# A change to a kernel

A Trainium2 kernel in raw Bass. Each change is traced through the code before it is run; then its result is given, and at the end why.

## The reference

~~~python
import numpy as np
import jax
import jax.numpy as jnp
def _softmax(x, axis=-1):
    return jax.nn.softmax(x, axis=axis)
def _gelu(x):
    return jax.nn.gelu(x, approximate=True)
def _silu(x):
    return jax.nn.silu(x)
def _sigmoid(x):
    return jax.nn.sigmoid(x)
def _layernorm(x, axis=-1, eps=1e-05):
    m = jnp.mean(x, axis=axis, keepdims=True)
    v = jnp.var(x, axis=axis, keepdims=True)
    return (x - m) / jnp.sqrt(v + eps)
def _scatter_add(tgt, idx, src, axis=0):
    return tgt.at[idx].add(src)
def _segment_sum(src, seg, n):
    return jax.ops.segment_sum(src, seg, n)
kernel_name = 'mk_cond_resid_d2_seqx_r2_4a87ed'
def setup_inputs(seed: int=0):
    np.random.seed(seed)
    _w = jnp.asarray
    def _rec_inputs():
        import jax
        import jax.numpy as jnp
        _rk = jax.random.key(seed)
        x = -0.000125 + 0.9999 * jax.random.normal(jax.random.fold_in(_rk, 1), (4, 1024, 512), jnp.float32)
        _lenS = 1024 - jax.random.randint(jax.random.fold_in(_rk, 7), (4,), 0, max(1, 1024 // 4) + 1, jnp.int32)
        _lenS2 = 1024 - jax.random.randint(jax.random.fold_in(_rk, 8), (4,), 0, max(1, 1024 // 4) + 1, jnp.int32)
        cond_1024 = 0.00513981 + 1.0024 * jax.random.normal(jax.random.fold_in(_rk, 11), (4, 512), jnp.float32)
        return (x, cond_1024)
    x, cond_1024 = _rec_inputs()
    def _L0_cond_setup():
        import jax, jax.numpy as jnp
        import numpy as np
        IN_FEATURES = 512
        OUT_FEATURES = 512
        BATCH = 32
        SEQ = 512
        EPS = 1e-08
        key = jax.random.key(seed)
        k1, k2, k3 = jax.random.split(key, 3)
        Efou = jax.random.normal(k1, (BATCH, SEQ, IN_FEATURES), dtype=jnp.float32)
        y = jax.random.normal(k2, (BATCH, IN_FEATURES), dtype=jnp.float32)
        weight = jax.random.normal(k3, (IN_FEATURES, OUT_FEATURES), dtype=jnp.float32)
        return {'Efou': Efou, 'y': y, 'weight': weight}
    _L0_cond_all = _L0_cond_setup()
    _L0_cond_in = {k: v for k, v in _L0_cond_all.items() if k in ('weight',)}
    del _L0_cond_all
    def _L1_cond_setup():
        import jax, jax.numpy as jnp
        import numpy as np
        D, HS, HE, E, K = (512, 1024, 512, 8, 2)
        B, T = (4, 512)
        N_SHARED = 1
        key = jax.random.key(seed)
        ks = jax.random.split(key, 9)
        g = lambda k, shape, s: jax.random.normal(k, shape, jnp.float32) * s
        return {'x': g(ks[0], (B, T, D), 1.0), 't_emb': g(ks[1], (B, D), 1.0), 'router_W': g(ks[2], (2 * D, E), 0.01), 'router_bias': jnp.zeros((E,), jnp.float32), 'w1': g(ks[3], (D, HS), 0.02), 'w3': g(ks[4], (D, HS), 0.02), 'w2': g(ks[5], (HS, D), 0.02), 'W1e': g(ks[6], (E, D, HE), 0.02), 'W2e': g(ks[7], (E, HE, D), 0.02)}
    _L1_cond_all = _L1_cond_setup()
    _L1_cond_in = {k: v for k, v in _L1_cond_all.items() if k in ('router_W', 'router_bias', 'w1', 'w3', 'w2', 'W1e', 'W2e')}
    del _L1_cond_all
    return {'x': x, 'cond_1024': cond_1024, 'L0_cond_weight': _L0_cond_in['weight'], 'L1_cond_router_W': _L1_cond_in['router_W'], 'L1_cond_router_bias': _L1_cond_in['router_bias'], 'L1_cond_w1': _L1_cond_in['w1'], 'L1_cond_w3': _L1_cond_in['w3'], 'L1_cond_w2': _L1_cond_in['w2'], 'L1_cond_W1e': _L1_cond_in['W1e'], 'L1_cond_W2e': _L1_cond_in['W2e']}
def reference(x, cond_1024, L0_cond_weight, L1_cond_router_W, L1_cond_router_bias, L1_cond_w1, L1_cond_w3, L1_cond_w2, L1_cond_W1e, L1_cond_W2e):
    import jax
    import jax.numpy as jnp
    def _L0_cond_ref(Efou, y, weight):
        import jax, jax.numpy as jnp
        import numpy as np
        IN_FEATURES = 512
        OUT_FEATURES = 512
        BATCH = 32
        SEQ = 512
        EPS = 1e-08
        scale = 1.0 / np.sqrt(np.float32(weight.shape[0]))
        ys = y * scale
        d = jax.lax.rsqrt(jnp.einsum('bi,io->bo', ys * ys, weight * weight) + EPS)
        out = jnp.einsum('bsi,io->bso', Efou * ys[:, None, :], weight) * d[:, None, :]
        return out
    def _L1_cond_ref(x, t_emb, router_W, router_bias, w1, w3, w2, W1e, W2e):
        import jax, jax.numpy as jnp
        import numpy as np
        D, HS, HE, E, K = (512, 1024, 512, 8, 2)
        B, T = (4, 512)
        N_SHARED = 1
        Bb, Tt, C = x.shape
        xf = x.reshape(-1, C)
        tf = jnp.broadcast_to(t_emb[:, None, :], (Bb, Tt, C)).reshape(-1, C)
        N = xf.shape[0]
        shared = jax.nn.silu(xf @ w1) * (xf @ w3) @ w2
        s = jax.nn.sigmoid((jnp.concatenate([xf, tf], axis=-1) @ router_W).astype(jnp.float32))
        sel_scores = s + router_bias
        _, topk_idx = jax.lax.top_k(sel_scores, K)
        s_sel = jnp.take_along_axis(s, topk_idx, axis=1)
        denom = s_sel.sum(axis=1, keepdims=True)
        gates = jnp.where(denom > 1e-09, s_sel / (denom + 1e-09), 1.0 / K).astype(x.dtype)
        combine = jnp.zeros((N, E), x.dtype).at[jnp.arange(N)[:, None], topk_idx].add(gates)
        h = jax.nn.gelu(jnp.einsum('nc,ech->enh', xf, W1e), approximate=False)
        y = jnp.einsum('enh,ehc->enc', h, W2e)
        routed = jnp.einsum('ne,enc->nc', combine, y)
        return ((shared + routed) / (N_SHARED + K)).reshape(Bb, Tt, C)
    x = x + _L0_cond_ref(x, cond_1024, L0_cond_weight)
    x = x + _L1_cond_ref(x, cond_1024, L1_cond_router_W, L1_cond_router_bias, L1_cond_w1, L1_cond_w3, L1_cond_w2, L1_cond_W1e, L1_cond_W2e)
    return x
_drawn_inputs = setup_inputs
def setup_inputs(seed=0):
    import zlib
    import numpy as np
    out = dict(_drawn_inputs(seed))
    spreads = {'L1_cond_router_bias': (0.0, 0.769)}
    factors = {'L1_cond_router_W': 19.985}
    for name, (base, spread) in spreads.items():
        noise = np.random.default_rng([zlib.crc32(name.encode()), seed]).standard_normal(out[name].shape)
        drawn = base * np.exp(spread * noise) if base else spread * noise
        out[name] = jnp.asarray(drawn.astype(out[name].dtype))
    for name, factor in factors.items():
        out[name] = (out[name] * factor).astype(out[name].dtype)
    return out
~~~

## The kernel

This version passes the check below. Parts that the changes do not touch are left out, as marked.

~~~python
import numpy as np
import concourse.bass as bass
from concourse import mybir
from concourse.alu_op_type import AluOpType as ALU
from contextlib import ExitStack
FP32 = mybir.dt.float32
FP32R = mybir.dt.float32r
INT32 = mybir.dt.int32
ACT = mybir.ActivationFunctionType
AX = mybir.AxisListType
P = 128
BATCH, SEQ, D = 4, 1024, 512
TOK = BATCH * SEQ
DC = D // P
HS = 1024
HC = HS // P
HE = 512
E = 8
K = 2
BLK = 512
NBLK = TOK // BLK
SUB = BLK // P
NT = TOK // P
RING = 4
TILES = K * TOK // P + E - 1
PAIR = 2
PADDED = -(-TILES // PAIR) * PAIR
SLOTS = PADDED * P
TURNS = TILES // RING
PADROWS = P
EPS = 1e-8
THIRD = 1.0 / 3.0
PIECE = 1024
HALF = DC * D
EP = E * 2 * HALF // PIECE
WRING = 4
HRING = 2 * WRING
KIB = 1024
C_ID, C_TRI, C_ONE, C_THR, C_REV, C_TIX, C_END = 0, 128, 256, 384, 416, 424, 424 + TILES
def piece_at(n, hc):
# ... lines 41 to 47 left out
def shared_moe_kernel(nc, xT, w0, condT, router_w, router_b, shared_w, expert_w, consts, tokid, padslots, padrows, out):
    ctx = ExitStack()
    with ctx:
        base = -(-nc.sbuf_base // 128) * 128
        def sb(name, shape, dt, kib):
            return nc.alloc_sbuf_tensor_at(name, [P] + shape, dt, offset=base + int(kib * KIB))
        def sem(name):
            return ctx.enter_context(nc.semaphore(name))
# ... lines 56 to 66 left out
        xh = sb("xh", [2, DC, BLK], FP32R, 128)
        xl = sb("xl", [2, DC, BLK], FP32R, 112)
        xg = sb("xg", [RING, D], FP32, 144)
        xgth = sb("xgth", [2, DC, P], FP32R, 152)
        xgtl = sb("xgtl", [2, DC, P], FP32R, 156)
        hid = sb("hid", [2, HE], FP32, 128)
        hidth = sb("hidth", [2, DC, P], FP32R, 132)
        hidtl = sb("hidtl", [2, DC, P], FP32R, 136)
        ys = sb("ys", [RING, D], FP32, 176)
        xs = sb("xs", [2, PAIR, D], FP32, 192)
        x1tok = sb("x1tok", [2, SUB, D], FP32, 160)
        w0sq = sb("w0sq", [DC, D], FP32, 160)
        xres = sb("xres", [SUB, D], FP32, 160)
        outst = sb("outst", [SUB, D], FP32, 168)
        idrw = sb("idrw", [DC, P + E], FP32, 176)
        condp = sb("condp", [DC, BATCH, E], FP32, 179)
        logp = sb("logp", [NT, DC, E], FP32, 180)
        gh = sb("gh", [2, BLK], FP32R, 176)
        gl = sb("gl", [2, BLK], FP32R, 180)
        w0s = sb("w0s", [DC, D], FP32, 184)
        sil = sb("sil", [2, BLK], FP32, 184)
        gm = sb("gm", [2, BLK], FP32, 188)
        wraw = sb("wraw", [2, 1024], FP32, 192)
        rt = sb("rt", [8, NT * E], FP32, 192)
        at = [200.0]
        def small(name, shape, dt=FP32):
            n = 1
            for s in shape:
                n *= s
            t = sb(name, shape, dt, at[0])
            at[0] += -(-n * 4 // 32) * 32 / KIB
            assert base + at[0] * KIB <= nc.sbuf_usable_end
            return t
        cst = small("cst", [C_END])
# ... lines 101 to 105 left out
        modsq = small("modsq", [DC, BATCH])
        dvar = small("dvar", [DC, BATCH])
        dtmp = small("dtmp", [DC, BATCH])
        dsc = small("dsc", [DC, BATCH])
        rconst = small("rconst", [BATCH, E])
        score = small("score", [NT, E])
        tid = small("tid", [NT], INT32)
        rec = small("rec", [K, NT, 2], INT32)
        sadr = small("sadr", [K, NT], INT32)
        slot = small("slot", [PADDED, 2], INT32)
        turn_of = small("turn_of", [TILES], INT32)
        place_of = small("place_of", [TILES], INT32)
        loads = small("loads", [3, E], INT32)
        o8 = small("o8", [8, E])
        e8 = small("e8", [6, E])
        s32 = small("s32", [8, NT])
        pairs = [ctx.enter_context(nc.psum_tensor(f"banks{2 * i}", [P, 2, 512], FP32)) for i in range(4)]
        bank = [pairs[i // 2][:, i % 2, :] for i in range(8)]
        lin_ps, tok_ps, misc_ps = bank[0:2], pairs[1:3], bank[6]
        a_ps, b_ps, o_ps = bank[0:2], bank[2:4], bank[4:8]
        rank_ps = bank[0]
        xt_ps, h_ps, ht_ps, y_ps = bank[0:2], bank[2:4], bank[4:6], bank[6:8]
        def chunks(s):
            return tok_ps[s % 2][:, :, 0:2 * (P + E)].rearrange("p b (c n) -> p b c n", c=2)
        x1t_d = nc.dram_tensor("x1t_d", [NBLK, P, DC, BLK], FP32)
        x1_d = nc.dram_tensor("x1_d", [TOK + PADROWS, D], FP32)
        xs_d = nc.dram_tensor("xs_d", [SLOTS, D], FP32)
        we_d = nc.dram_tensor("we_d", [EP, P, 2, PIECE], FP32R)
        slots_d = nc.dram_tensor("slots_d", [SLOTS, 2], INT32)
        small_in = sem("small_in")
        cond_in = sem("cond_in")
        w0_in = [sem(f"w0_in{k}") for k in range(2)]
        pads_in = sem("pads_in")
        xin_in = [sem(f"xin_in{j}") for j in range(2)]
        wraw_in = [sem(f"wraw_in{j}") for j in range(2)]
        xh_ready, xl_ready = sem("xh_ready"), sem("xl_ready")
        wmh_ready, wml_ready = sem("wmh_ready"), sem("wml_ready")
        prep = sem("prep")
# ... lines 144 to 151 left out
        w_high, w_split = sem("w_high"), sem("w_split")
        logit_done, score_done = sem("logit_done"), sem("score_done")
        ab_done, sil_done = sem("ab_done"), sem("sil_done")
        gm_done = sem("gm_done")
        gh_ready, gl_ready = sem("gh_ready"), sem("gl_ready")
        down_done, o_done = sem("down_done"), sem("o_done")
        xres_in, out_stored = sem("xres_in"), sem("out_stored")
        step = sem("step")
        mask_done, rank_mm, rank_done = sem("mask_done"), sem("rank_mm"), sem("rank_done")
        sadr_done, listed, slots_in, tables_done = sem("sadr_done"), sem("listed"), sem("slots_in"), sem("tables_done")
        er_in = [sem(f"er_in{j}") for j in range(2)]
        eh_ready, el_ready = sem("eh_ready"), sem("el_ready")
        ehl_out = [sem(f"ehl_out{j}") for j in range(2)]
        we_in = [sem(f"we_in{i}") for i in range(HRING)]
        weights_in = sem("weights_in")
        rows_in = [sem(f"rows_in{j}") for j in range(2)]
        staged = [sem(f"staged{j}") for j in range(2)]
        xg_in = [sem(f"xg_in{j}") for j in range(2)]
        tx_done, th_done, mm1_done, mm2_done = sem("tx_done"), sem("th_done"), sem("mm1_done"), sem("mm2_done")
        xgth_done, hidth_done = sem("xgth_done"), sem("hidth_done")
        xgt_done, hid_done, hidt_done = sem("xgt_done"), sem("hid_done"), sem("hidt_done")
        ys_done = sem("ys_done")
        added = sem("added")
        block = ctx.enter_context(nc.Block())
        @block.sync
        def _(sp):
# ... lines 178 to 183 left out
                sp.dma_start(w0s[:, :, k * D // 2:(k + 1) * D // 2], w0[:, :, k * D // 2:(k + 1) * D // 2]).then_inc(w0_in[k], 16)
            sp.dma_start(rw[:, :, :], router_w).then_inc(small_in, 16)
            sp.dma_start(xin[:, 0], xT[0]).then_inc(xin_in[0], 16)
            sp.dma_start(cst[:, :], consts).then_inc(small_in, 16)
            sp.dma_start(rb[:, :], router_b).then_inc(small_in, 16)
            sp.dma_start(tid[:, :], tokid).then_inc(small_in, 16)
            sp.dma_start(xin[:, 1], xT[1]).then_inc(xin_in[1], 16)
            for j in range(2):
                sp.dma_start(wraw[:, j, :], shared_w[j]).then_inc(wraw_in[j], 16)
            sp.dma_start(slots_d[:, :].rearrange("(p t) c -> p (t c)", p=P), padslots).then_inc(pads_in, 16)
            sp.dma_start(x1_d[TOK:TOK + PADROWS, :], padrows).then_inc(pads_in, 16)
            sp.dma_start(out[TOK:TOK + PADROWS, :], padrows).then_inc(pads_in, 16)
            for n in range(NBLK):
                j = n % 2
                sp.wait_ge(xh_ready, 4 * n + 4)
                sp.wait_ge(x1t_done, 4 * n + 4 + 2)
                if n < NBLK - 2:
                    sp.dma_start(xin[:, j], xT[n + 2]).then_inc(xin_in[j], 16)
                else:
                    sp.wait_ge(x1t_out[j], 16 + 16)
# ... lines 204 to 215 left out
            def load_res(n):
                sp.wait_ge(o_done, 4 * n)
                sp.dma_start(xres[:, :, :], x1_d[bass.ds(n * BLK, BLK), :].rearrange("(s p) d -> p s d", p=P)).then_inc(xres_in, 16)
            def store_out(n):
                sp.wait_ge(o_done, 4 * n + 4)
                sp.dma_start(out[bass.ds(n * BLK, BLK), :].rearrange("(s p) d -> p s d", p=P), outst[:, :, :]).then_inc(out_stored, 16)
            def load_x1t(n, j):
                sp.wait_ge(xh_ready, 4 * (NBLK + n + 1))
                sp.wait_ge(xl_ready, 4 * (NBLK + n + 1))
                sp.dma_start(xin[:, j], x1t_d[bass.ds(n + 2, 1)].rearrange("a p c t -> p (a c) t")).then_inc(xin_in[j], 16)
            def move_piece(n, hc):
                q, _, half, j = piece_at(n, hc)
                if q + 1 < EP:
                    sp.wait_ge(ehl_out[1 - j], 16 * half + 16)
                    sp.dma_start(eraw[:, 1 - j, 1], expert_w[q + 1]).then_inc(er_in[1 - j], 16)
                sp.wait_ge(el_ready, q + 1)
                sp.dma_start(we_d[q].rearrange("p s n -> p (s n)").bitcast(FP32), ehl[:, j].bitcast(FP32)).then_inc(ehl_out[j], 16)
# ... lines 233 to 242 left out
            def table(row_, r, most):
                return sp.value_load(loads[0:1, row_, r:r + 1], min_val=0, max_val=most)
            def load_weight(i, e, place):
                sp.dma_start(we[:, place, i % 2].rearrange("p a h s c n -> p (a h) (s c n)").bitcast(FP32),
                             we_d[bass.ds(e * 4 + i % 2 * 2, 2)].rearrange("h p s n -> p h (s n)").bitcast(FP32)).then_inc(we_in[i % HRING], 16)
            def weight_loaded(i):
                sp.wait_ge(we_in[i % HRING], 16 * (i // HRING) + 16)
                sp.sem_inc(weights_in, 1)
            sp.wait_ge(tables_done, 3)
            first = [table(0, r, E - 1) for r in range(WRING)]
            for j in range(2):
                sp.wait_ge(ehl_out[j], 16 * EP // 2 + 16)
            load_weight(0, first[0], slice(0, 1))
            for n in (NBLK - 2, NBLK - 1):
                store_out(n - 1)
                load_res(n)
            weight_loaded(0)
            sp.wait_ge(ab_done, HC * NBLK)
            load_weight(1, first[0], slice(0, 1))
            store_out(NBLK - 1)
            weight_loaded(1)
            for i in range(2, HRING):
                load_weight(i, first[i // 2], slice(i // 2, i // 2 + 1))
                weight_loaded(i)
            for r in range(WRING, E):
                e, place, over = table(0, r, E - 1), table(1, r, WRING - 1), table(2, r, TILES)
                sp.wait_ge(mm2_done, over + 1)
                for i in (2 * r, 2 * r + 1):
                    load_weight(i, e, bass.ds(place, 1))
                    weight_loaded(i)
            sp.wait_ge(pads_in, 48)
            sp.wait_ge(out_stored, 16 * NBLK)
            sp.wait_ge(added, 16 * TILES)
        @block.tensor
        def _(pe):
            pe.sem_inc(lin_done, 1)
            pe.sem_inc(tok_done, 5)
            pe.sem_inc(mm2_done, 1)
            for o in range(DC):
                if o % 2 == 0:
# ... lines 283 to 287 left out
            def condition_logits():
                pe.wait_ge(prep, 5)
                pe.wait_ge(small_in, 64)
                for c in range(DC):
                    last = pe.matmul(misc_ps[:, 16:16 + BATCH * E], ones, condp[:, c].rearrange("p b e -> p (b e)"),
                                     start=(c == 0), stop=(c == DC - 1))
                last.then_inc(misc_done, 1)
# ... lines 295 to 348 left out
            def shared_block(n, j):
                for hc in range(HC):
                    up(n, hc, j)
                    if hc:
                        down(n, hc - 1)
                    else:
                        down(n - 1, HC - 1)
# ... lines 356 to 364 left out
            for hc in range(HC):
                if hc == 5:
                    pe.wait_ge(mask_done, 1)
                    pe.wait_ge(gm_done, HC + 4 + 1 + 2)
                    pe.matmul(rank_ps[:, 0:NT * E], tri, rt[:, 4, :], start=True, stop=True)
                    pe.matmul(rank_ps[:, NT * E:2 * NT * E], ones, rt[:, 4, :], start=True, stop=True).then_inc(rank_mm, 1)
                if hc == 6:
                    pe.wait_ge(rank_done, 1)
# ... lines 373 to 377 left out
            with pe.Fori(1, NBLK // 2) as h:
                for j in range(2):
                    shared_block(2 * h + j, j)
            def transpose_x(t, k, turn):
                if k % PAIR == 0:
                    pe.wait_ge(xg_in[k // PAIR % 2], 16 * turn + 16)
                pe.wait_ge(xgt_done, t + 1)
                for c in range(DC):
                    last = pe.transpose(xt_ps[k % 2][:, c * P:(c + 1) * P], xg[:, k % RING, c * P:(c + 1) * P], ident)
                last.then_inc(tx_done, 1)
            def transpose_h(t, k):
                pe.wait_ge(hid_done, t + 1 + 2)
                pe.wait_ge(hidt_done, t + 1)
                for c in range(DC):
                    last = pe.transpose(ht_ps[k % 2][:, c * P:(c + 1) * P], hid[:, k % 2, c * P:(c + 1) * P], ident)
                last.then_inc(th_done, 1)
            def product(ps, high, low, place, m):
                for c in range(DC):
                    w_hi, w_lo = (we[:, bass.ds(place, 1), m, c // 2, part, c % 2, :].rearrange("p a n -> p (a n)") for part in range(2))
                    pe.matmul(ps, high[:, c, :], w_hi, start=(c == 0), stop=False)
                    pe.matmul(ps, high[:, c, :], w_lo, start=False, stop=False)
                    last = pe.matmul(ps, low[:, c, :], w_hi, start=False, stop=(c == DC - 1))
                return last
            def expert_of(t):
                return (pe.value_load(turn_of[0:1, bass.ds(t, 1)], min_val=0, max_val=E - 1),
                        pe.value_load(place_of[0:1, bass.ds(t, 1)], min_val=0, max_val=WRING - 1))
            def matmul1(t, k):
                turn, place = expert_of(t)
                pe.wait_ge(weights_in, 2 * turn + 1)
                pe.wait_ge(xgt_done, t + 1 + 2)
                pe.wait_ge(hid_done, t + 1)
                product(h_ps[k % 2][:, :], xgth[:, k % 2], xgtl[:, k % 2], place, 0).then_inc(mm1_done, 1)
            def matmul2(t, k):
                turn, place = expert_of(t)
                pe.wait_ge(weights_in, 2 * turn + 2)
                pe.wait_ge(hidt_done, t + 1 + 2)
                pe.wait_ge(ys_done, t + 1)
                product(y_ps[k % 2][:, :], hidth[:, k % 2], hidtl[:, k % 2], place, 1).then_inc(mm2_done, 1)
            pe.wait_ge(tables_done, 3)
            pe.wait_ge(gm_done, HC * NBLK - 1 + 2)
            transpose_x(0, 0, 0)
# ... lines 419 to 439 left out
        def _(act):
            act.sem_inc(x1_done, 2)
            act.sem_inc(hid_done, 2)
            def x_high(j, c):
                act.activation(xh[:, j, c, :], xin[:, j, c, :], ACT.Copy).then_inc(xh_ready, 1)
            def weight_high(b):
                if b > 1:
                    act.wait_ge(lin_done, 2 * DC * (b - 1) + 1)
                for c in range(DC):
                    act.activation(wmh[:, b % 2, c, :], w0s[:, c, :], ACT.Copy,
                                   scale=mod[:, c, b:b + 1]).then_inc(wmh_ready, 1)
            def by_token(n, turn, j):
                act.wait_ge(x1_out[j], 16 * turn + 16)
                for s in range(SUB):
                    act.wait_ge(tok_done, 4 * n + s + 1 + 5)
# ... lines 455 to 458 left out
                act.wait_ge(x1_done, SUB * n + SUB + 2)
                act.dma_start(x1_d[bass.ds(n * BLK, BLK), :].rearrange("(s p) d -> p s d", p=P), x1tok[:, j]).then_inc(x1_out[j], 16)
            for k in range(2):
                act.wait_ge(w0_in[k], 16)
# ... lines 463 to 481 left out
            def w2_high(g):
                act.wait_ge(wraw_in[g % 2], 16 * ((HC + g) // 2) + 16)
                act.wait_ge(lin_done, DC * NBLK + 1)
                act.activation(w2h[:, 2 * g:2 * g + 2, :].rearrange("p b n -> p (b n)"), wraw[:, g % 2, :],
                               ACT.Copy).then_inc(w_high, 1)
# ... lines 487 to 489 left out
            def gate(n, hc):
                act.wait_ge(ab_done, HC * n + hc + 1)
                act.activation(sil[:, hc % 2, :], a_ps[hc % 2][:, :], ACT.Silu).then_inc(sil_done, 1)
            def hidden_high(n, hc):
                act.wait_ge(gm_done, HC * n + hc + 1 + 2)
                act.activation(gh[:, hc % 2, :], gm[:, hc % 2, :], ACT.Copy).then_inc(gh_ready, 1)
            def next_high(n, hc, j, turn):
                if hc == 2:
                    act.wait_ge(xin_in[(j + 1) % 2], 16 * turn + 16)
                    act.wait_ge(ab_done, HC * n)
                if 2 <= hc < 2 + DC:
                    x_high((j + 1) % 2, hc - 2)
            def piece_high(n, hc):
                if piece_at(n, hc):
                    _, half, _, j = piece_at(n, hc)
                    act.wait_ge(er_in[j], 16 * half + 16)
                    act.activation(ehl[:, j, 0], eraw[:, j, 1], ACT.Copy).then_inc(eh_ready, 1)
            def block_steps(n, j, turn, pieces=True):
                for hc in range(HC):
                    gate(n, hc)
                    if turn is not None:
                        next_high(n, hc, j, turn)
                    hidden_high(n, hc)
                    if pieces:
                        piece_high(n, hc)
# ... lines 515 to 519 left out
                    w2_high(1 + hc // 2)
                piece_high(0, hc)
            block_steps(1, 1, NBLK // 2 + 1)
            with act.Fori(1, NBLK // 2 - 1) as h:
                block_steps(2 * h, 0, NBLK // 2 + h)
                block_steps(2 * h + 1, 1, NBLK // 2 + h + 1)
            block_steps(NBLK - 2, 0, NBLK - 1, False)
            def load_rows(t, k, turn):
                j = k // PAIR % 2
                act.wait_ge(staged[j], 16 * turn + 16)
                act.dma_start(xg[:, k % RING:k % RING + PAIR, :],
                              xs_d[bass.ds(t * P, PAIR * P), :].rearrange("(t p) d -> p t d", p=P)).then_inc(xg_in[j], 16)
            act.wait_ge(xl_ready, DC * 2 * NBLK)
            load_rows(0, 0, 0)
            load_rows(PAIR, PAIR, 0)
            block_steps(NBLK - 1, 1, None, False)
            def take_x(t, k):
                act.wait_ge(tx_done, t + 1)
                act.activation(xgth[:, k % 2].rearrange("p c n -> p (c n)"), xt_ps[k % 2][:, :], ACT.Copy).then_inc(xgth_done, 1)
            def experts_step(t, k, turn, more=True, rows=True):
                act.wait_ge(mm1_done, t + 1)
                act.activation(hid[:, k % 2, :], h_ps[k % 2][:, :], ACT.Gelu).then_inc(hid_done, 1)
                if more:
# ... lines 543 to 554 left out
        def _(dve):
            steps = [0]
            def then(ins):
                steps[0] += 1
                ins.then_inc(step, 1)
                dve.wait_ge(step, steps[0])
# ... lines 561 to 565 left out
            dve.wait_ge(cond_in, 16)
            dve.tensor_scalar(mod[:, :, :], cnd[:, :, :], float(np.float32(1.0) / np.sqrt(np.float32(D))), None, ALU.mult).then_inc(prep, 1)
            dve.wait_ge(prep, 1)
            dve.tensor_tensor(modsq[:, :, :], mod[:, :, :], mod[:, :, :], ALU.mult).then_inc(prep, 1)
            for k in range(2):
                half = slice(k * D // 2, (k + 1) * D // 2)
                dve.wait_ge(w0_in[k], 16)
                dve.tensor_tensor(w0sq[:, :, half], w0s[:, :, half], w0s[:, :, half], ALU.mult).then_inc(prep, 1)
            def x_low(m, j, c):
                dve.wait_ge(xh_ready, DC * m + c + 1)
                dve.tensor_tensor(xl[:, j, c, :], xin[:, j, c, :], xh[:, j, c, :].bitcast(FP32), ALU.subtract).then_inc(xl_ready, 1)
            def weight_low(b, c):
                dve.wait_ge(wmh_ready, DC * b + c + 1)
                dve.scalar_tensor_tensor(wml[:, b % 2, c, :], w0s[:, c, :], mod[:, c, b:b + 1],
                                         wmh[:, b % 2, c, :].bitcast(FP32), ALU.mult, ALU.subtract).then_inc(wml_ready, 1)
            for c in range(DC):
                weight_low(0, c)
# ... lines 583 to 585 left out
            dve.tensor_tensor(condp[:, :, :, :], cnd[:, :, :].unsqueeze(3).to_broadcast([P, DC, BATCH, E]),
                              rw[:, DC:2 * DC, :].unsqueeze(2).to_broadcast([P, DC, BATCH, E]), ALU.mult).then_inc(prep, 1)
            dve.wait_ge(misc_done, 1)
            dve.tensor_scalar(dvar[:, :, :].rearrange("p c b -> p (c b)"), misc_ps[:, 0:DC * BATCH], EPS, None,
# ... lines 590 to 598 left out
            for n in range(NBLK):
                j = n % 2
                for o in range(DC):
# ... lines 602 to 606 left out
                    dve.scalar_tensor_tensor(x1t[:, j, o, :], lin_ps[o % 2][:, :], dsc[:, o, n // 2:n // 2 + 1],
                                             xin[:, j, o, :], ALU.mult, ALU.add).then_inc(x1t_done, 1)
                    if j == 0 and n + 2 < NBLK:
                        weight_low(n // 2 + 1, o)
# ... lines 611 to 613 left out
                w_hi = w13h[:, n].rearrange("p m c n -> p (m c n)").bitcast(FP32)
                dve.tensor_tensor(w13l[:, n].rearrange("p m c n -> p (m c n)"), wraw[:, j, :], w_hi, ALU.subtract).then_inc(w_split, 1)
            def w2_low(g):
                dve.wait_ge(w_high, HC + g + 1)
                dve.tensor_tensor(w2l[:, 2 * g:2 * g + 2, :].rearrange("p b n -> p (b n)"), wraw[:, g % 2, :],
                                  w2h[:, 2 * g:2 * g + 2, :].rearrange("p b n -> p (b n)").bitcast(FP32),
                                  ALU.subtract).then_inc(w_split, 1)
            w2_low(0)
            dve.wait_ge(misc_done, 2)
# ... lines 623 to 626 left out
            dve.tensor_tensor(score[:, :, :].rearrange("p (b t) e -> p b t e", b=BATCH),
                              score[:, :, :].rearrange("p (b t) e -> p b t e", b=BATCH),
                              rconst[:, :, :].unsqueeze(2).to_broadcast([P, BATCH, NT // BATCH, E]), ALU.add).then_inc(logit_done, 1)
            def product(n, hc):
                dve.wait_ge(sil_done, HC * n + hc + 1)
                dve.tensor_tensor(gm[:, hc % 2, :], sil[:, hc % 2, :], b_ps[hc % 2][:, :], ALU.mult).then_inc(gm_done, 1)
            def hidden_low(n, hc):
                dve.wait_ge(gh_ready, HC * n + hc + 1)
                dve.tensor_tensor(gl[:, hc % 2, :], gm[:, hc % 2, :], gh[:, hc % 2, :].bitcast(FP32), ALU.subtract).then_inc(gl_ready, 1)
            def output(n):
                dve.wait_ge(down_done, HC * (n + 1))
                dve.wait_ge(xres_in, 16 * (n + 1))
                dve.wait_ge(out_stored, 16 * n)
                for s in range(SUB):
                    dve.scalar_tensor_tensor(outst[:, s, :], o_ps[s][:, :], THIRD, xres[:, s, :], ALU.mult, ALU.add).then_inc(o_done, 1)
            def block_step(n, hc, j, more):
                product(n, hc)
                if more and 2 <= hc < 2 + DC:
                    x_low(NBLK + n + 1, (j + 1) % 2, hc - 2)
                hidden_low(n, hc)
            def row(r, shape=(NT, E), dt=None):
                v = rt[:, r, :] if dt is None else rt[:, r, :].bitcast(dt)
                return v.rearrange("p (a b) -> p a b", b=shape[1])
            def per_tile(v):
                return v.unsqueeze(2).to_broadcast([P, NT, E])
            def per_expert(v):
                return v.unsqueeze(1).to_broadcast([P, NT, E])
            SEL, KEY, CHOICE, MASK = 0, 1, (2, 3), 4
# ... lines 655 to 677 left out
            WITHIN, TOTAL, PING, PONG, POS = 0, 1, 5, 6, 7
            def scan_tiles():
                src = TOTAL
                for d, dst in ((1, PING), (2, PONG), (4, PING), (8, PONG), (16, PING)):
                    dve.tensor_copy(row(dst)[:, 0:d, :], row(src)[:, 0:d, :])
                    then(dve.tensor_tensor(row(dst)[:, d:NT, :], row(src)[:, d:NT, :], row(src)[:, 0:NT - d, :], ALU.add))
                    src = dst
            def first_slots():
                count = row(PING)[:, NT - 1, :]
                then(dve.tensor_tensor(row(PONG, (E, NT)), count.unsqueeze(2).to_broadcast([P, E, NT]),
                                       cst[:, C_THR:C_THR + NT].unsqueeze(1).to_broadcast([P, E, NT]), ALU.is_gt))
                then(dve.tensor_reduce(e8[:, 0, :], row(PONG, (E, NT)), AX.X, ALU.add))
                src = 0
                for d, dst in ((1, 1), (2, 2), (4, 1)):
                    dve.tensor_copy(e8[:, dst, 0:d], e8[:, src, 0:d])
                    then(dve.tensor_tensor(e8[:, dst, d:E], e8[:, src, d:E], e8[:, src, 0:E - d], ALU.add))
                    src = dst
                then(dve.tensor_tensor(e8[:, 3, :], e8[:, 1, :], e8[:, 0, :], ALU.subtract))
                then(dve.tensor_scalar(e8[:, 4, :], e8[:, 3, :], float(P), None, ALU.mult))
                then(dve.tensor_tensor(row(POS), row(PING), row(TOTAL), ALU.subtract))
                then(dve.tensor_tensor(row(POS), row(POS), row(WITHIN), ALU.add))
                then(dve.tensor_tensor(row(POS), row(POS), per_expert(e8[:, 4, :]), ALU.add))
            def slot_rows():
                for k in range(K):
                    pos = s32[:, 3, :].bitcast(INT32)
                    tile_, part = s32[:, 4, :].bitcast(INT32), s32[:, 5, :].bitcast(INT32)
                    then(dve.tensor_tensor(row(PONG), row(CHOICE[k]), row(POS), ALU.mult))
                    then(dve.tensor_reduce(s32[:, 0, :], row(PONG), AX.X, ALU.add))
                    then(dve.tensor_copy(pos, s32[:, 0, :]))
                    then(dve.tensor_single_scalar(tile_, pos, 7, ALU.logical_shift_right))
                    then(dve.tensor_single_scalar(part, pos, P - 1, ALU.bitwise_and))
                    dve.scalar_tensor_tensor(sadr[:, k, :], part, float(PADDED), tile_, ALU.mult, ALU.add).then_inc(sadr_done, 1)
            def turns():
                some, upto, place, last, turn = (o8[:, r, :] for r in (0, 1, 2, 3, 4))
                index = cst[:, C_TIX:C_TIX + E]
                then(dve.tensor_scalar(some, e8[:, 0, :], 0.5, None, ALU.is_gt))
                src = 0
                for d, dst in ((1, 2), (2, 3), (4, 1)):
                    dve.tensor_copy(o8[:, dst, 0:d], o8[:, src, 0:d])
                    then(dve.tensor_tensor(o8[:, dst, d:E], o8[:, src, d:E], o8[:, src, 0:E - d], ALU.add))
                    src = dst
                used = o8[:, 1, E - 1:E]
                then(dve.tensor_tensor(turn, index, upto, ALU.subtract))
                then(dve.tensor_scalar(turn, turn, used, None, ALU.add))
                then(dve.scalar_tensor_tensor(last, upto, -1.0, turn, ALU.add, ALU.subtract))
                then(dve.tensor_tensor(last, last, some, ALU.mult))
                then(dve.tensor_tensor(turn, turn, last, ALU.add))
                then(dve.tensor_scalar(last, index, used, None, ALU.min))
                then(dve.tensor_scalar(place, last, float(WRING), float(-WRING), ALU.is_ge, ALU.mult))
                then(dve.tensor_tensor(place, place, last, ALU.add))
                dve.tensor_copy(loads[:, 1, :], place)
                match = rt[:, PING, 0:E * E].rearrange("p (a b) -> p a b", b=E)
                def pick(row_, wanted, values):
                    then(dve.tensor_tensor(match, turn.unsqueeze(1).to_broadcast([P, E, E]),
                                           wanted.unsqueeze(2).to_broadcast([P, E, E]), ALU.is_equal))
                    then(dve.tensor_tensor(match, match, values.unsqueeze(1).to_broadcast([P, E, E]), ALU.mult))
                    then(dve.tensor_reduce(o8[:, 5, :], match, AX.X, ALU.add))
                    return dve.tensor_copy(loads[:, row_, :], o8[:, 5, :])
                then(pick(0, last, index))
                then(dve.tensor_scalar(last, last, float(-WRING), None, ALU.add))
                pick(2, last, e8[:, 1, :]).then_inc(tables_done, 1)
            def tile_tables():
                then(dve.tensor_scalar(o8[:, 7, :], o8[:, 0, :], -2.0 * TILES, 2.0 * TILES, ALU.mult, ALU.add))
                then(dve.tensor_tensor(o8[:, 7, :], o8[:, 7, :], e8[:, 1, :], ALU.add))
                then(dve.tensor_scalar(o8[:, 6, :], o8[:, 1, :], -1.0, None, ALU.add))
                cmp_ = rt[0:1, PING:PING + 3, :].rearrange("p a b -> p (a b)")[:, 0:TILES * E].rearrange("p (t e) -> p t e", e=E)
                then(dve.tensor_tensor(cmp_, o8[0:1, 7, :].unsqueeze(1).to_broadcast([1, TILES, E]),
                                       cst[0:1, C_TIX:C_TIX + TILES].unsqueeze(2).to_broadcast([1, TILES, E]), ALU.is_le))
                turn, place = rt[0:1, WITHIN, 0:TILES], rt[0:1, TOTAL, 0:TILES]
                then(dve.tensor_reduce(turn, cmp_, AX.X, ALU.add))
                then(dve.tensor_scalar(turn, turn, o8[0:1, 6, E - 1:E], None, ALU.min))
                dve.tensor_copy(turn_of[0:1, :], turn).then_inc(tables_done, 1)
                then(dve.tensor_scalar(place, turn, float(WRING), float(-WRING), ALU.is_ge, ALU.mult))
                dve.tensor_tensor(place_of[0:1, :], place, turn, ALU.add).then_inc(tables_done, 1)
            def piece_low(n, hc):
                if piece_at(n, hc):
                    q, _, _, j = piece_at(n, hc)
                    dve.wait_ge(eh_ready, q + 1)
                    dve.tensor_tensor(ehl[:, j, 1], eraw[:, j, 1], ehl[:, j, 0].bitcast(FP32), ALU.subtract).then_inc(el_ready, 1)
            for hc in range(HC):
                block_step(0, hc, 0, True)
# ... lines 759 to 768 left out
            for hc in range(HC):
# ... lines 770 to 772 left out
                if hc == 1:
                    dve.tensor_tensor(row(MASK), row(CHOICE[0]), row(CHOICE[1]), ALU.add).then_inc(mask_done, 1)
                    gates()
                if hc == 4:
                    dve.wait_ge(rank_mm, 1)
                    then(dve.tensor_copy(rt[:, WITHIN:TOTAL + 1, :].rearrange("p a b -> p (a b)"), rank_ps[:, :]))
                    dve.sem_inc(rank_done, 1)
                    scan_tiles()
                if hc == 5:
                    first_slots()
                if hc == 6:
                    slot_rows()
                if hc == 7:
                    turns()
                    tile_tables()
                piece_low(1, hc)
            with dve.Fori(1, NBLK // 2 - 1) as h:
                for j in range(2):
                    for hc in range(HC):
                        block_step(2 * h + j, hc, j, True)
                        if hc == 0:
                            output(2 * h + j - 1)
# ... lines 795 to 800 left out
            def take_x(t, k):
                dve.wait_ge(xgth_done, t + 1)
                dve.tensor_tensor(xgtl[:, k % 2].rearrange("p c n -> p (c n)"), xt_ps[k % 2][:, :],
                                  xgth[:, k % 2].rearrange("p c n -> p (c n)").bitcast(FP32), ALU.subtract).then_inc(xgt_done, 1)
            def take_h(t, k):
                dve.wait_ge(hidth_done, t + 1)
                dve.tensor_tensor(hidtl[:, k % 2].rearrange("p c n -> p (c n)"), ht_ps[k % 2][:, :],
                                  hidth[:, k % 2].rearrange("p c n -> p (c n)").bitcast(FP32), ALU.subtract).then_inc(hidt_done, 1)
            def take_y(t, k, reused=True):
                dve.wait_ge(mm2_done, t + 1 + 1)
                if reused:
                    dve.wait_ge(added, 16 * (t + 1 - RING))
                dve.tensor_scalar(ys[:, k % RING, :], y_ps[k % 2][:, :], slot[:, bass.ds(t, 1), 1].bitcast(FP32), None,
                                  ALU.mult).then_inc(ys_done, 1)
            take_x(0, 0)
            output(NBLK - 1)
            dve.wait_ge(slots_in, 16)
            take_x(1, 1)
            take_h(0, 0)
# ... lines 820 to 829 left out
            for t in range(RING * TURNS + 1, TILES):
                if t + 1 < TILES:
                    take_x(t + 1, t + 1)
                take_y(t - 1, t - 1)
                take_h(t, t)
            take_y(TILES - 1, TILES - 1)
        @block.gpsimd
        def _(pool):
            IO = bass.IndirectOffsetOnAxis
            pool.wait_ge(pads_in, 48)
            for k in range(K):
                pool.wait_ge(sadr_done, k + 1)
                for i in range(NT):
                    pool.indirect_dma_start(slots_d[:, :], IO(sadr[:, k, i:i + 1], 0), rec[:, k, i, :], None).then_inc(listed, 16)
            pool.wait_ge(listed, 16 * K * NT)
            pool.dma_start(slot[:, :, :], slots_d[:, :].rearrange("(p t) c -> p t c", p=P)).then_inc(slots_in, 16)
            pool.wait_ge(slots_in, 16)
            pool.wait_ge(tables_done, 3)
            for j in range(2):
                pool.wait_ge(x1_out[j], 16 * NBLK // 2 + 16)
            def store_rows(g):
                pool.wait_ge(rows_in[g % 2], 16 * PAIR * (g // 2 + 1))
                pool.dma_start(xs_d[g * PAIR * P:(g + 1) * PAIR * P, :].rearrange("(t p) d -> p t d", p=P),
                               xs[:, g % 2]).then_inc(staged[g % 2], 16)
            for g in range(PADDED // PAIR):
                if g >= 2:
                    pool.wait_ge(staged[g % 2], 16 * (g // 2))
                for k in range(PAIR):
                    t = g * PAIR + k
                    pool.indirect_dma_start(xs[:, g % 2, k, :], None, x1_d[:, :], IO(slot[:, t, 0:1], 0)).then_inc(rows_in[g % 2], 16)
                if g:
                    store_rows(g - 1)
            store_rows(PADDED // PAIR - 1)
            def scatter(t):
                pool.wait_ge(ys_done, t + 1 + 2)
                if t:
                    pool.wait_ge(added, 16 * t)
                pool.indirect_dma_start(out[:, :], IO(slot[:, t, 0:1], 0), ys[:, t % RING, :], None,
                                        compute_op=ALU.add).then_inc(added, 16)
            pool.wait_ge(out_stored, 16 * NBLK)
            for t in range(TILES):
                scatter(t)
def _by_partition(a, chunks):
    a = a.reshape(*a.shape[:-2], chunks, P, a.shape[-1])
    return np.ascontiguousarray(np.swapaxes(a, -3, -2))
# ... lines 875 to 886 left out
def kernel(**inputs):
# ... lines 888 to 910 left out
    args = {n: nc.dram_tensor(n, v.shape, mybir.dt.from_np(v.dtype), kind="ExternalInput").ap() for n, v in arrays.items()}
    out = nc.dram_tensor("out", (TOK + PADROWS, D), FP32, kind="ExternalOutput").ap()
# ... lines 913 to 916 left out
~~~

## The check

Each version is built for the chip and then run in the instruction-level simulator with its race detector on. The run must end, and the outputs must be finite and agree with the reference within bounds. A version can fail by a data race, a semaphore race, a deadlock, NaN or inf, wrong values, a read of memory that it has not written, or a refusal by the build. The simulator fills memory that was never written with NaN and refuses most reads of bytes that still belong to an earlier tile. The race detector takes semaphore waits and drains, with what follows from them, as order. Queue order serves between TensorE's matmuls and transposes, except in the row-tile case below; on another engine it does not order a compute instruction's write after an earlier compute instruction's read, whatever the distance. It also counts as data races, when nothing orders them, two engines on one PSUM bank and 32-partition quadrant, reads included; two matmuls from different row tiles of one tiling mode into one bank and quadrant; and two Pool instructions in which different Q7 cores both read or both write the same 16 partitions, the cores being counted from each operand's start partition. A wait on an engine's compute instruction covers its earlier compute instructions. Most reads of SBUF or PSUM bytes last written under another tensor's name are refused, padding included.

## Change 1, to the kernel above

~~~diff
--- before.py
+++ after.py
@@ -28,6 +28,8 @@
 SLOTS = PADDED * P
 TURNS = TILES // RING
 PADROWS = P
+ROW = D + 2
+XB = 4
 EPS = 1e-8
 THIRD = 1.0 / 3.0
 PIECE = 1024
@@ -73,7 +75,7 @@
         hidth = sb("hidth", [2, DC, P], FP32R, 132)
         hidtl = sb("hidtl", [2, DC, P], FP32R, 136)
         ys = sb("ys", [RING, D], FP32, 176)
-        xs = sb("xs", [2, PAIR, D], FP32, 192)
+        xrow = sb("xrow", [XB, ROW], FP32, 192)
         x1tok = sb("x1tok", [2, SUB, D], FP32, 160)
         w0sq = sb("w0sq", [DC, D], FP32, 160)
         xres = sb("xres", [SUB, D], FP32, 160)
@@ -88,7 +90,7 @@
         gm = sb("gm", [2, BLK], FP32, 188)
         wraw = sb("wraw", [2, 1024], FP32, 192)
         rt = sb("rt", [8, NT * E], FP32, 192)
-        at = [200.0]
+        at = [200.125]
         def small(name, shape, dt=FP32):
             n = 1
             for s in shape:
@@ -112,6 +114,8 @@
         tid = small("tid", [NT], INT32)
         rec = small("rec", [K, NT, 2], INT32)
         sadr = small("sadr", [K, NT], INT32)
+        padr = small("padr", [2 * E], INT32)
+        pad = small("pad", [3, 2 * E])
         slot = small("slot", [PADDED, 2], INT32)
         turn_of = small("turn_of", [TILES], INT32)
         place_of = small("place_of", [TILES], INT32)
@@ -128,10 +132,10 @@
         def chunks(s):
             return tok_ps[s % 2][:, :, 0:2 * (P + E)].rearrange("p b (c n) -> p b c n", c=2)
         x1t_d = nc.dram_tensor("x1t_d", [NBLK, P, DC, BLK], FP32)
-        x1_d = nc.dram_tensor("x1_d", [TOK + PADROWS, D], FP32)
-        xs_d = nc.dram_tensor("xs_d", [SLOTS, D], FP32)
+        x1_d = nc.dram_tensor("x1_d", [TOK, D], FP32)
+        xs_d = nc.dram_tensor("xs_d", [SLOTS + P, ROW], FP32)
         we_d = nc.dram_tensor("we_d", [EP, P, 2, PIECE], FP32R)
-        slots_d = nc.dram_tensor("slots_d", [SLOTS, 2], INT32)
+        xs_rec = xs_d[0:SLOTS, D:ROW].rearrange("(t p) c -> p t c", p=P).bitcast(INT32)
         small_in = sem("small_in")
         cond_in = sem("cond_in")
         w0_in = [sem(f"w0_in{k}") for k in range(2)]
@@ -158,14 +162,15 @@
         xres_in, out_stored = sem("xres_in"), sem("out_stored")
         step = sem("step")
         mask_done, rank_mm, rank_done = sem("mask_done"), sem("rank_mm"), sem("rank_done")
-        sadr_done, listed, slots_in, tables_done = sem("sadr_done"), sem("listed"), sem("slots_in"), sem("tables_done")
+        sadr_done, slots_in, tables_done = sem("sadr_done"), sem("slots_in"), sem("tables_done")
         er_in = [sem(f"er_in{j}") for j in range(2)]
         eh_ready, el_ready = sem("eh_ready"), sem("el_ready")
         ehl_out = [sem(f"ehl_out{j}") for j in range(2)]
         we_in = [sem(f"we_in{i}") for i in range(HRING)]
         weights_in = sem("weights_in")
-        rows_in = [sem(f"rows_in{j}") for j in range(2)]
-        staged = [sem(f"staged{j}") for j in range(2)]
+        xrow_in = [sem(f"xrow_in{b}") for b in range(XB)]
+        xrow_out = [sem(f"xrow_out{b}") for b in range(XB)]
+        rec_put, pad_done, zero_in, pad_out = sem("rec_put"), sem("pad_done"), sem("zero_in"), sem("pad_out")
         xg_in = [sem(f"xg_in{j}") for j in range(2)]
         tx_done, th_done, mm1_done, mm2_done = sem("tx_done"), sem("th_done"), sem("mm1_done"), sem("mm2_done")
         xgth_done, hidth_done = sem("xgth_done"), sem("hidth_done")
@@ -190,8 +195,6 @@
             sp.dma_start(xin[:, 1], xT[1]).then_inc(xin_in[1], 16)
             for j in range(2):
                 sp.dma_start(wraw[:, j, :], shared_w[j]).then_inc(wraw_in[j], 16)
-            sp.dma_start(slots_d[:, :].rearrange("(p t) c -> p (t c)", p=P), padslots).then_inc(pads_in, 16)
-            sp.dma_start(x1_d[TOK:TOK + PADROWS, :], padrows).then_inc(pads_in, 16)
             sp.dma_start(out[TOK:TOK + PADROWS, :], padrows).then_inc(pads_in, 16)
             for n in range(NBLK):
                 j = n % 2
@@ -249,6 +252,10 @@
                 sp.wait_ge(we_in[i % HRING], 16 * (i // HRING) + 16)
                 sp.sem_inc(weights_in, 1)
             sp.wait_ge(tables_done, 3)
+            sp.wait_ge(pad_out, 16 * 2 * E)
+            for b in range(XB):
+                sp.wait_ge(xrow_out[b], 16 * (K * NT // XB))
+            sp.dma_start(slot[:, :, :], xs_rec).then_inc(slots_in, 16)
             first = [table(0, r, E - 1) for r in range(WRING)]
             for j in range(2):
                 sp.wait_ge(ehl_out[j], 16 * EP // 2 + 16)
@@ -270,7 +277,7 @@
                 for i in (2 * r, 2 * r + 1):
                     load_weight(i, e, bass.ds(place, 1))
                     weight_loaded(i)
-            sp.wait_ge(pads_in, 48)
+            sp.wait_ge(pads_in, 16)
             sp.wait_ge(out_stored, 16 * NBLK)
             sp.wait_ge(added, 16 * TILES)
         @block.tensor
@@ -526,10 +533,12 @@
             block_steps(NBLK - 2, 0, NBLK - 1, False)
             def load_rows(t, k, turn):
                 j = k // PAIR % 2
-                act.wait_ge(staged[j], 16 * turn + 16)
                 act.dma_start(xg[:, k % RING:k % RING + PAIR, :],
-                              xs_d[bass.ds(t * P, PAIR * P), :].rearrange("(t p) d -> p t d", p=P)).then_inc(xg_in[j], 16)
+                              xs_d[bass.ds(t * P, PAIR * P), 0:D].rearrange("(t p) d -> p t d", p=P)).then_inc(xg_in[j], 16)
             act.wait_ge(xl_ready, DC * 2 * NBLK)
+            act.wait_ge(pad_out, 16 * 2 * E)
+            for b in range(XB):
+                act.wait_ge(xrow_out[b], 16 * (K * NT // XB))
             load_rows(0, 0, 0)
             load_rows(PAIR, PAIR, 0)
             block_steps(NBLK - 1, 1, None, False)
@@ -697,16 +706,28 @@
                 then(dve.tensor_tensor(row(POS), row(PING), row(TOTAL), ALU.subtract))
                 then(dve.tensor_tensor(row(POS), row(POS), row(WITHIN), ALU.add))
                 then(dve.tensor_tensor(row(POS), row(POS), per_expert(e8[:, 4, :]), ALU.add))
+            def pad_rows():
+                begin, upto, dummy = (pad[:, r, :] for r in range(3))
+                used = e8[:, 1, E - 1:E]
+                then(dve.tensor_copy(dummy[:, 0:1], tid[:, 0:1]))
+                then(dve.tensor_tensor(begin[:, 0:E], e8[:, 4, :], row(PING)[:, NT - 1, :], ALU.add))
+                then(dve.tensor_scalar(upto[:, 0:E], e8[:, 1, :], float(P), None, ALU.mult))
+                then(dve.tensor_scalar(upto[:, E:2 * E], cst[:, C_THR:C_THR + E], 0.0, float(SLOTS), ALU.mult, ALU.add))
+                then(dve.tensor_scalar(begin[:, E:E + 1], used, float(P), None, ALU.mult))
+                then(dve.tensor_scalar(begin[:, E:2 * E], cst[:, C_THR:C_THR + E], begin[:, E:E + 1], None, ALU.add))
+                then(dve.tensor_scalar(begin, begin, dummy[:, 0:1], None, ALU.add))
+                then(dve.tensor_tensor(upto, begin, upto, ALU.is_lt))
+                then(dve.tensor_scalar(dummy[:, 0:1], dummy[:, 0:1], float(SLOTS), None, ALU.add))
+                then(dve.tensor_scalar(begin, begin, dummy[:, 0:1], None, ALU.subtract))
+                then(dve.tensor_tensor(begin, begin, upto, ALU.mult))
+                then(dve.tensor_scalar(begin, begin, dummy[:, 0:1], None, ALU.add))
+                dve.tensor_copy(padr[:, :], begin).then_inc(pad_done, 1)
             def slot_rows():
                 for k in range(K):
-                    pos = s32[:, 3, :].bitcast(INT32)
-                    tile_, part = s32[:, 4, :].bitcast(INT32), s32[:, 5, :].bitcast(INT32)
                     then(dve.tensor_tensor(row(PONG), row(CHOICE[k]), row(POS), ALU.mult))
                     then(dve.tensor_reduce(s32[:, 0, :], row(PONG), AX.X, ALU.add))
-                    then(dve.tensor_copy(pos, s32[:, 0, :]))
-                    then(dve.tensor_single_scalar(tile_, pos, 7, ALU.logical_shift_right))
-                    then(dve.tensor_single_scalar(part, pos, P - 1, ALU.bitwise_and))
-                    dve.scalar_tensor_tensor(sadr[:, k, :], part, float(PADDED), tile_, ALU.mult, ALU.add).then_inc(sadr_done, 1)
+                    then(dve.tensor_copy(sadr[:, k, :], s32[:, 0, :]))
+                    dve.sem_inc(sadr_done, 1)
             def turns():
                 some, upto, place, last, turn = (o8[:, r, :] for r in (0, 1, 2, 3, 4))
                 index = cst[:, C_TIX:C_TIX + E]
@@ -782,6 +803,7 @@
                     first_slots()
                 if hc == 6:
                     slot_rows()
+                    pad_rows()
                 if hc == 7:
                     turns()
                     tile_tables()
@@ -836,30 +858,36 @@
         @block.gpsimd
         def _(pool):
             IO = bass.IndirectOffsetOnAxis
-            pool.wait_ge(pads_in, 48)
-            for k in range(K):
-                pool.wait_ge(sadr_done, k + 1)
-                for i in range(NT):
-                    pool.indirect_dma_start(slots_d[:, :], IO(sadr[:, k, i:i + 1], 0), rec[:, k, i, :], None).then_inc(listed, 16)
-            pool.wait_ge(listed, 16 * K * NT)
-            pool.dma_start(slot[:, :, :], slots_d[:, :].rearrange("(p t) c -> p t c", p=P)).then_inc(slots_in, 16)
-            pool.wait_ge(slots_in, 16)
-            pool.wait_ge(tables_done, 3)
+            def load_row(q):
+                pool.dma_start(xrow[:, q % XB, 0:D], x1_d[q % NT * P:(q % NT + 1) * P, :]).then_inc(xrow_in[q % XB], 16)
+            def put_row(q):
+                k, i, b = q // NT, q % NT, q % XB
+                pool.wait_ge(xrow_in[b], 16 * (q // XB) + 16)
+                pool.tensor_copy(xrow[:, b, D:ROW].bitcast(INT32), rec[:, k, i, :]).then_inc(rec_put, 1)
+                pool.wait_ge(rec_put, q + 1)
+                pool.indirect_dma_start(xs_d[:, :], IO(sadr[:, k, i:i + 1], 0), xrow[:, b, :], None).then_inc(xrow_out[b], 16)
             for j in range(2):
                 pool.wait_ge(x1_out[j], 16 * NBLK // 2 + 16)
-            def store_rows(g):
-                pool.wait_ge(rows_in[g % 2], 16 * PAIR * (g // 2 + 1))
-                pool.dma_start(xs_d[g * PAIR * P:(g + 1) * PAIR * P, :].rearrange("(t p) d -> p t d", p=P),
-                               xs[:, g % 2]).then_inc(staged[g % 2], 16)
-            for g in range(PADDED // PAIR):
-                if g >= 2:
-                    pool.wait_ge(staged[g % 2], 16 * (g // 2))
-                for k in range(PAIR):
-                    t = g * PAIR + k
-                    pool.indirect_dma_start(xs[:, g % 2, k, :], None, x1_d[:, :], IO(slot[:, t, 0:1], 0)).then_inc(rows_in[g % 2], 16)
+            pool.wait_ge(tables_done, 3)
+            pool.wait_ge(sadr_done, K)
+            pool.wait_ge(pad_done, 1)
+            pool.dma_start(xrow[:, XB - 1, 0:D], padrows).then_inc(zero_in, 16)
+            pool.dma_start(xrow[:, XB - 1, D:ROW].bitcast(INT32), padslots[:, 0:2]).then_inc(zero_in, 16)
+            for q in range(XB - 1):
+                load_row(q)
+            pool.wait_ge(zero_in, 32)
+            for g in range(2 * E):
                 if g:
-                    store_rows(g - 1)
-            store_rows(PADDED // PAIR - 1)
+                    pool.wait_ge(pad_out, 16 * g)
+                pool.indirect_dma_start(xs_d[:, :], IO(padr[:, g:g + 1], 0), xrow[:, XB - 1, :], None).then_inc(pad_out, 16)
+            pool.wait_ge(pad_out, 16 * 2 * E)
+            load_row(XB - 1)
+            for q in range(K * NT):
+                put_row(q)
+                if 1 <= q and q - 1 + XB < K * NT:
+                    pool.wait_ge(xrow_out[(q - 1) % XB], 16 * ((q - 1) // XB) + 16)
+                    load_row(q - 1 + XB)
+            pool.wait_ge(slots_in, 16)
             def scatter(t):
                 pool.wait_ge(ys_done, t + 1 + 2)
                 if t:
~~~

### Trace

1. The diff, hunk by hunk.
- Constants: `ROW = D + 2` = 514, `XB = 4`.
- SBUF: `xs` goes and `xrow` [4, 514] comes at 192; `at` starts at 200.125; `padr` and `pad` are new.
- DRAM: `x1_d` loses its pad rows, `xs_d` becomes [9344, 514], `slots_d` goes, and `xs_rec` is a view of the last two columns.
- Semaphores: `listed`, `rows_in`, `staged` go; `xrow_in`, `xrow_out`, `rec_put`, `pad_done`, `zero_in`, `pad_out` come.
- SP: two pad DMAs removed, `slot` load moved here, final wait now `pads_in` 16.
- ACT: `load_rows` reads columns 0:D, with its waits hoisted.
- DVE: `pad_rows` added, `slot_rows` shortened.
- Pool: rewritten; `pads_in`, `listed` and `staged` waits removed.

2. Space. TILES = 64 + 7 = 71, PADDED = 72, SLOTS = 9216. `xrow` takes 4*514*4 = 8224 bytes, so it ends at 192 KiB + 8224 = 200.03 KiB, below 200.125. The small tensors grow by 128 + 64 + 192 = 384 bytes. The printed ones sum to 7264 bytes (cst 1984, modsq to dsc 256, rconst 128, score 1024, tid 128, rec 512, sadr 256, padr 64, pad 192, slot 576, two tile tables 576, loads 96, o8 256, e8 192, s32 1024). From 200.125 KiB that reaches about 207.22 KiB plus the unprinted ones, against roughly 208 usable. Lines 101 to 105 and `base` are unseen, so the total cannot be formed; nothing printed exceeds the limit.

3. `xrow` overlays `rt` and `wraw`. Is `rt` still read when Pool first writes? Pool waits `tables_done` 3. Its third increment is on `dve.tensor_tensor(place_of[0:1, :], place, turn, ALU.add)`, the last printed reader of `rt`, and that wait covers earlier DVE work. PE's reads of `rt[:, 4]` precede `rank_mm`, which DVE waited for. Closed.

4. `pad_rows` by numbers. `e8[4]` is 128 times the first tile, and `row(PING)[:, NT - 1, :]` holds the counts. For first slot 1024, count 1000 and 8 tiles: begin 2024, limit 2048; p = 0..23 give rows 2024..2047, and the others go to SLOTS + p. Tail: `used` lies between 64 and 71, so up to eight tiles remain; begin is `used*128` + threshold + p, eight columns. Thresholds come from `_constants`, which is left out, but `first_slots` counts tiles with them as multiples of 128. Every slot row is therefore written. The largest dummy row is 9343, inside 9344.

5. Hazards in `pad_rows`. Each result but the last, `padr`, passes through `then`, which waits on completion. One instruction has its scalar `begin[:, E:E + 1]` inside its output; with threshold 0 in that column the value rewritten is unchanged. `PING` is untouched by `slot_rows`, and `turns` overwrites it only after `pad_rows` is done. `sadr` is now the position itself, tile*128 + part, which matches `xs_d`'s `(t p)` rows. No fault.

6. Pool buffers. Trip q=0: `xrow_in[0]` ≥ 16, copy the record, `rec_put` ≥ 1, scatter. Trip q=1: scatter, then wait `xrow_out[0]` ≥ 16 and load q=4. Trip q=33: `xrow_in[1]` ≥ 144; afterwards `xrow_out[0]` (q-1=32) ≥ 144, load 36. Last, q=63: `xrow_in[3]` ≥ 256, no load. Each buffer has one load in flight, so no count is ambiguous. Buffer 3 holds the pad record until `pad_out` 256, then takes load 3. `zero_in` is waited for at its full 32.

7. Does the int32 Pool copy damage gate bits? The Trainium skill's GPSIMD page says the ordinary elementwise path computes in fp32. If the copy did so, a bit pattern near 2^30 would lose about six low bits, a relative gate error of some 4e-6; token ids are below 2^24 and exact. It cannot decide the result either way.

8. Scatter overlap in `xs_d`. Real positions are unique. Pad scatters may repeat dummy rows, and they are serialised by `pool.wait_ge(pad_out, 16 * g)`. All pad scatters finish before any real scatter. ACT and SP both wait for `pad_out` 256 and every `xrow_out[b]` at 16*16 = 256 before reading. Those two waits replace `staged` in full.

9. Could the new SP and ACT waits form a cycle? Pool needs `x1_out`, `tables_done`, `sadr_done`, `pad_done`: all from the linear stage and DVE's block 1. SP blocks only after its earlier loop, ACT before the last block. DVE's late `output` waits on SP, but Pool's rows need none of that. No cycle appears.

10. `slot`: SP loads it after those waits, increments `slots_in`, and DVE and Pool both wait for 16. The pad record is `padslots[:, 0:2]`; its contents are unprinted, but the old code used such records as the gather index into x1's pad rows and the scatter index into `out`.

11. The waits lost with `pool.wait_ge(pads_in, 48)`. It guarded three DMAs. Two targets are gone, but `sp.dma_start(out[TOK:TOK + PADROWS, :], padrows).then_inc(pads_in, 16)` remains. Who orders that write before Pool's accumulating scatter, whose pad records lead to those rows of `out`? The new Pool code names `pads_in` nowhere.

12. Indirect orders, tested. Pool's scatter waits `out_stored` 128, `ys_done` and `added`. `ys_done` leads back through `mm2_done` and `weights_in` to SP's `sem_inc`s, but SP reaches `sp.wait_ge(pads_in, 16)` only after all of them, at its end. `out_stored` counts later DMAs on the same SP queue. The Trainium skill's DMA page says completion is not FIFO per issuing engine, and that placing two DMAs on one queue is no substitute for waiting on the first one's semaphore. It also says a semaphore increment lands after earlier writes of the same SDMA engine, so a later 16-engine store would often follow in silicon; the check, however, counts semaphore waits and drains as order, and none names this DMA.

13. Does the scatter truly touch those rows? Expert counts are almost never all multiples of 128, so some tile below 71 holds pad records. Its accumulate reads and writes pad rows of `out`, which the SP DMA also writes.

14. Weighing. Steps 2 to 10 leave layout, values, names and progress intact. Step 12 leaves a zero-fill of `out`'s pad rows and an accumulating scatter into the same rows with no semaphore between them. This is certain in the printed order graph, though the fill would finish long before in time. The forecast is a data race on DRAM; the remaining doubt is whether later stores from the same queue are credited as order.

Verdict before the run: it fails with a data race (chance of passing: 23 in 100).

### Result

The version passed the check. It also gave the right result on a Trainium2 chip.

## Why change 1 passed

A near version produced NaN or inf:

~~~text
NonfiniteError: xs_d has 20480 nan elements, 15.625%
~~~

From that version to this one (the hunks that bear on the fault; 4 others are left out):

~~~diff
--- before.py
+++ after.py
@@ -132,7 +134,7 @@
         x1t_d = nc.dram_tensor("x1t_d", [NBLK, P, DC, BLK], FP32)
         x1_d = nc.dram_tensor("x1_d", [TOK, D], FP32)
-        xs_d = nc.dram_tensor("xs_d", [SLOTS, ROW], FP32)
+        xs_d = nc.dram_tensor("xs_d", [SLOTS + P, ROW], FP32)
         we_d = nc.dram_tensor("we_d", [EP, P, 2, PIECE], FP32R)
-        xs_rec = xs_d[:, D:ROW].rearrange("(t p) c -> p t c", p=P).bitcast(INT32)
+        xs_rec = xs_d[0:SLOTS, D:ROW].rearrange("(t p) c -> p t c", p=P).bitcast(INT32)
         small_in = sem("small_in")
         cond_in = sem("cond_in")
@@ -194,5 +196,4 @@
             for j in range(2):
                 sp.dma_start(wraw[:, j, :], shared_w[j]).then_inc(wraw_in[j], 16)
-            sp.dma_start(xs_rec, padslots.rearrange("p (t c) -> p t c", c=2)).then_inc(pads_in, 16)
             sp.dma_start(out[TOK:TOK + PADROWS, :], padrows).then_inc(pads_in, 16)
             for n in range(NBLK):
@@ -535,4 +537,5 @@
                               xs_d[bass.ds(t * P, PAIR * P), 0:D].rearrange("(t p) d -> p t d", p=P)).then_inc(xg_in[j], 16)
             act.wait_ge(xl_ready, DC * 2 * NBLK)
+            act.wait_ge(pad_out, 16 * 2 * E)
             for b in range(XB):
                 act.wait_ge(xrow_out[b], 16 * (K * NT // XB))
@@ -704,4 +707,20 @@
                 then(dve.tensor_tensor(row(POS), row(POS), row(WITHIN), ALU.add))
                 then(dve.tensor_tensor(row(POS), row(POS), per_expert(e8[:, 4, :]), ALU.add))
+            def pad_rows():
+                begin, upto, dummy = (pad[:, r, :] for r in range(3))
+                used = e8[:, 1, E - 1:E]
+                then(dve.tensor_copy(dummy[:, 0:1], tid[:, 0:1]))
+                then(dve.tensor_tensor(begin[:, 0:E], e8[:, 4, :], row(PING)[:, NT - 1, :], ALU.add))
+                then(dve.tensor_scalar(upto[:, 0:E], e8[:, 1, :], float(P), None, ALU.mult))
+                then(dve.tensor_scalar(upto[:, E:2 * E], cst[:, C_THR:C_THR + E], 0.0, float(SLOTS), ALU.mult, ALU.add))
+                then(dve.tensor_scalar(begin[:, E:E + 1], used, float(P), None, ALU.mult))
+                then(dve.tensor_scalar(begin[:, E:2 * E], cst[:, C_THR:C_THR + E], begin[:, E:E + 1], None, ALU.add))
+                then(dve.tensor_scalar(begin, begin, dummy[:, 0:1], None, ALU.add))
+                then(dve.tensor_tensor(upto, begin, upto, ALU.is_lt))
+                then(dve.tensor_scalar(dummy[:, 0:1], dummy[:, 0:1], float(SLOTS), None, ALU.add))
+                then(dve.tensor_scalar(begin, begin, dummy[:, 0:1], None, ALU.subtract))
+                then(dve.tensor_tensor(begin, begin, upto, ALU.mult))
+                then(dve.tensor_scalar(begin, begin, dummy[:, 0:1], None, ALU.add))
+                dve.tensor_copy(padr[:, :], begin).then_inc(pad_done, 1)
             def slot_rows():
                 for k in range(K):
@@ -785,4 +804,5 @@
                 if hc == 6:
                     slot_rows()
+                    pad_rows()
                 if hc == 7:
                     turns()
@@ -851,7 +871,16 @@
             pool.wait_ge(tables_done, 3)
             pool.wait_ge(sadr_done, K)
-            pool.wait_ge(pads_in, 32)
-            for q in range(XB):
+            pool.wait_ge(pad_done, 1)
+            pool.dma_start(xrow[:, XB - 1, 0:D], padrows).then_inc(zero_in, 16)
+            pool.dma_start(xrow[:, XB - 1, D:ROW].bitcast(INT32), padslots[:, 0:2]).then_inc(zero_in, 16)
+            for q in range(XB - 1):
                 load_row(q)
+            pool.wait_ge(zero_in, 32)
+            for g in range(2 * E):
+                if g:
+                    pool.wait_ge(pad_out, 16 * g)
+                pool.indirect_dma_start(xs_d[:, :], IO(padr[:, g:g + 1], 0), xrow[:, XB - 1, :], None).then_inc(pad_out, 16)
+            pool.wait_ge(pad_out, 16 * 2 * E)
+            load_row(XB - 1)
             for q in range(K * NT):
                 put_row(q)
~~~

The easiest break is a slot that no token fills. K*TOK = 8192 token records (4096 tokens, each listed twice) go into 9216 slots, leaving 1024 rows of `xs_d`, yet ACT's `load_rows` takes whole pairs of tiles.

The near version filled those rows only through `xs_rec`, columns 512 and 513; columns 0 to 511 stayed unwritten. Its message fits: 20480 / 512 = 40 rows, and 15.625% is 40 of 256, one `PAIR` of tiles. The read is likely `load_rows`; the message does not name it.

Here `pool.indirect_dma_start(xs_d[:, :], IO(padr[:, g:g + 1], 0), xrow[:, XB - 1, :], None)` writes all 514 columns. Sixteen columns of `padr` cover each expert's gap (at most 127 rows) and the tail of at most eight tiles; other partitions go to rows 9216 to 9343, which `SLOTS + P` makes room for. `act.wait_ge(pad_out, 16 * 2 * E)` puts the fill before the read. The deciding rule, that unwritten memory is NaN, comes from the check and the message.

Pool's dropped `pads_in` wait is covered by `pool.wait_ge(out_stored, 16 * NBLK)`. Each `store_out` has 128 partitions outermost, so k = 16, and the Trainium skill says each engine's increment lands after that engine's earlier writes.

The trace in hindsight. Step 12 went wrong. It took the skill's caveat that completion is not FIFO per issuing engine, whose example is a later k = 1 DMA, and never worked out k. `store_out` writes with `p` outermost, 128 rows, on 16 engines; `out_stored` at 128 needs every increment of all eight stores, issued after the `padrows` write on the same queue. The skill's strongly ordered increment then covers that write whatever its own k is, so "would often follow in silicon" was too weak.

What the detector credited is not run separately, but it reported no race. Step 14's "certain in the printed order graph" therefore falls.

Step 4 did show, with correct counts, that every slot row is written, but it did not check the columns, which the near version left unwritten, and the last step did not name this as the riskiest. Step 3 skipped `wraw`, which also shares these bytes: its last printed reader, `w2_low`, is earlier DVE work that `tables_done` covers too.

To carry over. When gathered tiles become rows scattered straight to DRAM, check that the padding rows get every column that a later whole-tile load reads. Before calling a dropped DMA wait a race, work out k for the later same-queue DMA that is still waited on in full.
